# A change to a kernel

A Trainium2 kernel in Tile for eight cores. Each change is traced through the code before it is run; then its result is given, and at the end why.

## The inputs

From the reference program:

~~~python
kernel_name = 'mk_xattn_seq_d2_seqx_r4_a64215'
~~~

The reference program's inputs, by name, type and shape, before any split over the cores:

~~~text
x: bfloat16 [4, 1024, 256]
ctx_1024: bfloat16 [4, 77, 256]
fside_Bx16xSxS2_0: bfloat16 [4, 16, 1024, 77]
L0_xattn_Wq: bfloat16 [256, 256]
L0_xattn_bq: bfloat16 [256]
L0_xattn_Wk: bfloat16 [256, 256]
L0_xattn_bk: bfloat16 [256]
L0_xattn_Wv: bfloat16 [256, 256]
L0_xattn_bv: bfloat16 [256]
L0_xattn_W1: bfloat16 [256, 256]
L0_xattn_b1: bfloat16 [256]
L0_xattn_W2: bfloat16 [256, 256]
L0_xattn_b2: bfloat16 [256]
L0_xattn_W3: bfloat16 [256, 256]
L0_xattn_b3: bfloat16 [256]
L0_xattn_gamma: bfloat16 [1]
L1_xattn_wq: bfloat16 [256, 1024]
L1_xattn_bq: bfloat16 [1024]
L1_xattn_wk: bfloat16 [256, 1024]
L1_xattn_bk: bfloat16 [1024]
L1_xattn_wv: bfloat16 [256, 1024]
L1_xattn_bv: bfloat16 [1024]
L1_xattn_wo: bfloat16 [1024, 256]
L1_xattn_bo: bfloat16 [256]
L1_xattn_ln_g: bfloat16 [256]
L1_xattn_ln_b: bfloat16 [256]
~~~

## The kernel

This version passes the check below.

~~~python
import ml_dtypes
import numpy as np
import concourse.bass as bass
from concourse import mybir
from concourse.libnrt import PhysicalAddress, get_dma_mask_from_physical
BF = mybir.dt.bfloat16
F32 = mybir.dt.float32
AF = mybir.ActivationFunctionType
OP = mybir.AluOpType
AX = mybir.AxisListType
D = 256
J = 77
H = 16
NC = 10
JP = 80
CORES = 8
def input_shard_spec():
    return {
        "x": (("core_a", "core_b"), "hbm", None),
        "ctx_1024": (("core_a", "core_b"), None, None),
        "fside_Bx16xSxS2_0": (("core_a", "core_b"), None, "hbm", None),
    }
def _consts():
    p = np.arange(128)
    ident = np.eye(128, dtype=np.float32)
    ind = (p[:, None] // 8 == p[None, :] // 8).astype(np.float32)
    ones = np.ones((128, 128), np.float32)
    return np.concatenate([ident, 2 * ident, ind, ones], axis=1).astype(ml_dtypes.bfloat16)
def kernel(tc, ins, outs):
    nc = tc.nc
    out = outs[0]
    mm = nc.tensor.matmul
    V = nc.vector
    S = nc.scalar
    G = nc.gpsimd
    cst_np = _consts()
    cst_dram = nc.inline_tensor(cst_np)
    with (
        tc.tile_pool(name="w", bufs=1) as w,
        tc.tile_pool(name="ps", bufs=1, space=bass.MemoryType.PSUM) as ps,
    ):
        cst = w.tile([128, cst_np.shape[1]], BF, name="cst")
        I = cst[:, 0:128]
        I2 = cst[:, 128:256]
        IND = cst[:, 256:384]
        ONES = cst[:, 384:512]
        ctx = w.tile([J, D], BF, name="ctx")
        x_sb = w.tile([128, 4, D], BF, name="x_sb")
        Wq = w.tile([128, 2, D + 1], BF, name="Wq")
        Wk = w.tile([128, 2, D], BF, name="Wk")
        Wv = w.tile([128, 2, D], BF, name="Wv")
        Ws = [w.tile([128, 2, D], BF, name=f"W{i}") for i in (1, 2, 3)]
        rows = w.tile([1, 4096], BF, name="rows")
        braw = w.tile([128, H, 4 * J], BF, name="braw")
        bias = w.tile([128, 4, NC, H, 8], BF, name="bias")
        wq = w.tile([128, 2, 1024], BF, name="wq")
        wk = w.tile([128, 2, 1024], BF, name="wk")
        wv = w.tile([128, 2, 1024], BF, name="wv")
        wo = w.tile([128, 8, D], BF, name="wo")
        def r2(ap):
            return ap.rearrange("(c p) d -> p c d", p=128)
        x_in = ins["x"][0]
        b_in = ins["fside_Bx16xSxS2_0"][0]
        nc.sync.dma_start(out=Wk[:], in_=r2(ins["L0_xattn_Wk"]))
        S.dma_start(out=cst[:], in_=cst_dram[:, :])
        G.dma_start(out=Wq[:, :, D : D + 1], in_=ins["L0_xattn_bq"].rearrange("(c p o) -> p c o", p=128, o=1))
        nc.sync.dma_start(out=Wq[:, :, :D], in_=r2(ins["L0_xattn_Wq"]))
        S.dma_start(out=x_sb[:], in_=x_in.rearrange("(p t) d -> p t d", t=4))
        nc.sync.dma_start(out=ctx[:], in_=ins["ctx_1024"][0])
        nc.sync.dma_start(out=Wv[:], in_=r2(ins["L0_xattn_Wv"]))
        S.dma_start(out=Ws[0][:], in_=r2(ins["L0_xattn_W1"]))
        nc.sync.dma_start(out=Ws[1][:], in_=r2(ins["L0_xattn_W2"]))
        S.dma_start(out=Ws[2][:], in_=r2(ins["L0_xattn_W3"]))
        roff = {}
        off = 0
        for k, n in (
            ("L0_xattn_gamma", 1), ("L0_xattn_bv", 256), ("L0_xattn_b1", 256), ("L0_xattn_b2", 256), ("L0_xattn_b3", 256),
            ("L1_xattn_bq", 1024), ("L1_xattn_bv", 1024), ("L1_xattn_bo", 256),
            ("L1_xattn_ln_g", 256), ("L1_xattn_ln_b", 256),
        ):
            if k == "L0_xattn_bv":
                off = 256
            roff[k] = (off, n)
            G.dma_start(out=rows[0:1, off : off + n], in_=ins[k].rearrange("(o n) -> o n", o=1))
            off += n
        def row(k, a=0, n=None):
            o, m = roff[k]
            return rows[0:1, o + a : o + a + (m if n is None else n)]
        nc.sync.dma_start(out=wk[:], in_=r2(ins["L1_xattn_wk"]))
        nc.sync.dma_start(out=wq[:], in_=r2(ins["L1_xattn_wq"]))
        for g in range(2):
            hs = slice(8 * g, 8 * g + 8)
            nc.sync.dma_start(
                out=braw[:, hs, :].rearrange("p h (t j) -> p h t j", j=J),
                in_=b_in[hs].rearrange("h (p t) j -> p h t j", t=4),
            )
        nc.sync.dma_start(out=wv[:], in_=r2(ins["L1_xattn_wv"]))
        nc.sync.dma_start(out=wo[:], in_=r2(ins["L1_xattn_wo"]))
        V.memset(bias[:, :, NC - 1, :, 5:8], -30000.0)
        epsc = w.tile([128, 1], F32, name="epsc")
        V.memset(epsc[:], 1e-6)
        ev = [w.tile([128, 8, D], BF, name=f"ev{i}") for i in range(4)]
        y = [w.tile([128, D], BF, name=f"y{i}") for i in range(4)]
        for e in ev:
            G.memset(e[:], 0.0)
        kbd = w.tile([128, 8, 2, JP], BF, name="kbd")
        V.memset(kbd[:], 0.0)
        B = w.tile([128, 2, NC, 128], BF, name="B")
        Mp = w.tile([128, NC, D], BF, name="Mp")
        vbd = w.tile([128, 8, NC, 32], BF, name="vbd")
        V.memset(vbd[:], 0.0)
        def pst(shape, dt, tag="s", bufs=6):
            if tag == "a":
                tag, bufs = "s", 6
            elif tag == "s":
                bufs = 6
            return ps.tile(shape, dt, tag=tag, bufs=bufs, name=tag)
        cT_ps = pst([128, 2, 128], BF, "a", 3)
        for c in range(2):
            nc.tensor.transpose(cT_ps[:, c, :J], ctx[:, c * 128 : (c + 1) * 128], I[:J, :J])
        ctxTp = w.tile([128, 2, JP], BF, name="ctxTp")
        V.memset(ctxTp[:, :, J:], 0.0)
        V.tensor_copy(ctxTp[:, :, :J], cT_ps[:, :, :J])
        ctxT = ctxTp[:, :, :J]
        Gs = w.tile([128, 2, D + 1], BF, name="Gs")
        for m in range(2):
            g_ps = pst([128, 512], F32, "a", 3)
            for k in range(2):
                mm(g_ps[:, : D + 1], Wk[:, k, m * 128 : (m + 1) * 128], Wq[:, k, :], start=k == 0, stop=k == 1)
            S.copy(Gs[:, m, :], g_ps[:, : D + 1])
        A = w.tile([128, 2, J], BF, name="A")
        a_ps = pst([128, 3, 128], F32, "a", 3)
        for m in range(2):
            for k in range(2):
                mm(a_ps[:, m, :J], Gs[:, k, m * 128 : (m + 1) * 128], ctxT[:, k, :], start=k == 0, stop=k == 1)
        c0 = w.tile([1, J], BF, name="c0")
        for k in range(2):
            mm(a_ps[0:1, 2, :J], Gs[:, k, D : D + 1], ctxT[:, k, :], start=k == 0, stop=k == 1)
        V.tensor_copy(A[:], a_ps[:, 0:2, :J])
        V.tensor_copy(c0[:], a_ps[0:1, 2, :J])
        xT = w.tile([128, 2, 512], BF, name="xT")
        for c in range(2):
            x_ps = pst([128, 512], BF, "a", 3)
            for t in range(4):
                nc.tensor.transpose(x_ps[:, t * 128 : (t + 1) * 128], x_sb[:, t, c * 128 : (c + 1) * 128], I)
            if c == 0:
                V.tensor_copy(xT[:, c, :], x_ps[:])
            else:
                S.copy(xT[:, c, :], x_ps[:])
        e_ps = pst([128, 4, 128], F32, "a", 3)
        for t in range(4):
            for k in range(2):
                mm(e_ps[:, t, :J], xT[:, k, t * 128 : (t + 1) * 128], A[:, k, :], start=k == 0, stop=False)
            mm(e_ps[:, t, :J], ONES[0:1, :], c0[:], start=False, stop=True)
        nm0 = w.tile([128, 4], F32, name="nm0")
        V.tensor_reduce(nm0[:], e_ps[:, :, :J], axis=AX.X, op=OP.max, negate=True)
        P0 = w.tile([128, 4, J], BF, name="P0")
        l0 = w.tile([128, 4], F32, name="l0")
        r0 = w.tile([128, 4], F32, name="r0")
        for t in range(4):
            S.activation(P0[:, t, :], e_ps[:, t, :J], AF.Exp, bias=nm0[:, t : t + 1], accum_out=l0[:, t : t + 1])
        V.reciprocal(r0[:], l0[:])
        P0n = w.tile([128, 4, J], BF, name="P0n")
        V.tensor_tensor(P0n[:], P0[:], r0[:].unsqueeze(2).to_broadcast([128, 4, J]), OP.mult)
        pT_ps = pst([128, 512], BF, "a", 3)
        for t in range(4):
            nc.tensor.transpose(pT_ps[:J, t * 128 : (t + 1) * 128], P0n[:, t, :], I)
        P0T = w.tile([J, 512], BF, name="P0T")
        V.tensor_copy(P0T[:], pT_ps[:J, :])
        gb_ps = pst([128, 2, 256], F32, "a", 3)
        WsT = w.tile([128, 2, D], BF, name="WsT")
        for m in range(2):
            for o in range(2):
                for i in range(3):
                    mm(gb_ps[:, m, o * 128 : (o + 1) * 128], Ws[i][:, o, m * 128 : (m + 1) * 128], I, start=i == 0, stop=i == 2)
        S.copy(WsT[:], gb_ps[:])
        wvT_ps = pst([128, 2, D], BF, "a", 3)
        for m in range(2):
            for o in range(2):
                nc.tensor.transpose(wvT_ps[:, m, o * 128 : (o + 1) * 128], Wv[:, o, m * 128 : (m + 1) * 128], I)
        WvT = w.tile([128, 2, D], BF, name="WvT")
        V.tensor_copy(WvT[:], wvT_ps[:])
        h_ps = pst([128, 2, D], F32, "a", 3)
        for m in range(2):
            for k in range(2):
                mm(h_ps[:, m, :], Wv[:, k, m * 128 : (m + 1) * 128], WsT[:, k, :], start=k == 0, stop=k == 1)
        Hs = w.tile([128, 2, D], BF, name="Hs")
        S.copy(Hs[:], h_ps[:])
        col_ps = pst([128, 512], F32, "a", 3)
        mm(col_ps[:, 0:1], ONES[0:1, :], row("L0_xattn_gamma"), start=True, stop=True)
        for m in range(2):
            mm(col_ps[:, 1 + m : 2 + m], row("L0_xattn_bv", m * 128, 128), ONES[0:1, 0:1], start=True, stop=True)
        cols = w.tile([128, 3], F32, name="cols")
        V.tensor_copy(cols[:], col_ps[:, 0:3])
        gam = w.tile([128, 1], F32, name="gam")
        V.tensor_scalar(gam[:], cols[:, 0:1], 0.5, None, OP.mult)
        bvc = w.tile([128, 2], BF, name="bvc")
        V.tensor_copy(bvc[:], cols[:, 1:3])
        bs_ps = pst([128, 512], F32, "a", 3)
        for o in range(2):
            for k in range(2):
                mm(bs_ps[:, o : o + 1], WsT[:, k, o * 128 : (o + 1) * 128], bvc[:, k : k + 1], start=k == 0, stop=False)
            for i in (1, 2, 3):
                mm(bs_ps[:, o : o + 1], row(f"L0_xattn_b{i}", o * 128, 128), ONES[0:1, 0:1], start=False, stop=i == 3)
        bsc = w.tile([128, 2], F32, name="bsc")
        V.tensor_scalar(bsc[:], bs_ps[:, 0:2], 0.5, None, OP.mult)
        v_ps = pst([128, 2, D], F32, "a", 3)
        for k in range(2):
            mm(v_ps[:J, 0, :], ctxT[:, k, :], WvT[:, k, :], start=k == 0, stop=False)
        mm(v_ps[:J, 0, :], ONES[0:1, :J], row("L0_xattn_bv"), start=False, stop=True)
        for k in range(2):
            mm(v_ps[:J, 1, :], ctxT[:, k, :], Hs[:, k, :], start=k == 0, stop=k == 1)
        vg = w.tile([J, D], BF, name="vg")
        S.activation(vg[:], v_ps[:J, 0, :], AF.Copy, scale=gam[:J, :])
        vW = w.tile([J, D], BF, name="vW")
        V.tensor_copy(vW[:], v_ps[:J, 1, :])
        x1T = w.tile([128, 2, 512], BF, name="x1T")
        for m in range(2):
            s_ps = pst([128, 512], F32, "a", 3)
            mm(s_ps[:], vW[:, m * 128 : (m + 1) * 128], P0T[:], start=True, stop=True)
            o_ps = pst([128, 512], F32, "s", 3)
            mm(o_ps[:], vg[:, m * 128 : (m + 1) * 128], P0T[:], start=True, stop=True)
            th = w.tile([128, 512], BF, name="th", bufs=2)
            S.activation(th[:], s_ps[:], AF.Tanh, bias=bsc[:, m : m + 1], scale=0.5)
            u = w.tile([128, 512], BF, name="u", bufs=2)
            V.scalar_tensor_tensor(u[:], th[:], 1.0, o_ps[:], OP.add, OP.mult)
            V.tensor_tensor(x1T[:, m, :], u[:], xT[:, m, :], OP.add)
        for g in range(2):
            k_ps = pst([128, 4, J], F32, "a", 3)
            for q in range(4):
                hp = g * 4 + q
                for k in range(2):
                    mm(k_ps[:, q, :], wk[:, k, hp * 128 : (hp + 1) * 128], ctxT[:, k, :], start=k == 0, stop=k == 1)
            S.mul(kbd[0:64, g * 4 : g * 4 + 4, 0, :J], k_ps[0:64, :, :], 0.125)
            V.tensor_scalar(kbd[64:128, g * 4 : g * 4 + 4, 1, :J], k_ps[64:128, :, :], 0.125, None, OP.mult)
        wqT = w.tile([128, 8, D], BF, name="wqT")
        for g in range(2):
            q_ps = pst([128, 4, D], BF, "a", 3)
            for q in range(4):
                for c in range(2):
                    nc.tensor.transpose(q_ps[:, q, c * 128 : (c + 1) * 128], wq[:, c, (g * 4 + q) * 128 : (g * 4 + q + 1) * 128], I)
            if g == 0:
                V.tensor_copy(wqT[:, g * 4 : g * 4 + 4, :], q_ps[:])
            else:
                S.copy(wqT[:, g * 4 : g * 4 + 4, :], q_ps[:])
        n = 0
        for c in range(2):
            for p0 in (0, 3, 6):
                npair = min(3, 8 - p0)
                b_ps = pst([128, 3, 2, JP], F32, "s", 3)
                for i in range(npair):
                    mm(b_ps[:, i, :, :], wqT[:, p0 + i, c * 128 : (c + 1) * 128], kbd[:, p0 + i, :, :], start=True, stop=True)
                dst = B[:, c, :, 16 * p0 : 16 * (p0 + npair)].rearrange("p c (q j) -> p q c j", j=8)
                src = b_ps[:, :npair, :, :].rearrange("p a b (c j) -> p (a b) c j", j=8)
                if n % 2 == 0:
                    V.tensor_copy(dst, src)
                else:
                    S.copy(dst, src)
                n += 1
        bq_ps = pst([128, 512], F32, "a", 3)
        for p in range(8):
            mm(bq_ps[:, p : p + 1], row("L1_xattn_bq", p * 128, 128), ONES[0:1, 0:1], start=True, stop=True)
        bqr = w.tile([128, 8, 128], BF, name="bqr")
        S.activation(bqr[:], bq_ps[:, 0:8].unsqueeze(2).to_broadcast([128, 8, 128]), AF.Copy, scale=0.5)
        crep = w.tile([128, H, JP], BF, name="crep")
        for p0 in (0, 3, 6):
            npair = min(3, 8 - p0)
            c_ps = pst([128, 3, 2, JP], F32, "s", 3)
            for i in range(npair):
                mm(c_ps[:, i, :, :], bqr[:, p0 + i, :], kbd[:, p0 + i, :, :], start=True, stop=True)
            S.copy(crep[:, 2 * p0 : 2 * (p0 + npair), :], c_ps[:, :npair, :, :].rearrange("p a b j -> p (a b) j"))
        for t in range(4):
            tj = slice(t * J, t * J + 72)
            V.tensor_tensor(
                bias[:, t, 0:9, :, :].rearrange("p c h j -> p h c j"),
                braw[:, :, tj].rearrange("p h (c j) -> p h c j", j=8),
                crep[:, :, 0:72].rearrange("p h (c j) -> p h c j", j=8), OP.add,
            )
            V.tensor_tensor(bias[:, t, 9, :, 0:5], braw[:, :, t * J + 72 : t * J + J], crep[:, :, 72:J], OP.add)
        for g in range(2):
            k_ps = pst([128, 4, JP], F32, "a", 3)
            for q in range(4):
                hp = g * 4 + q
                for k in range(2):
                    mm(k_ps[:, q, :], wv[:, k, hp * 128 : (hp + 1) * 128], ctxTp[:, k, :], start=k == 0, stop=False)
                mm(k_ps[:, q, :], row("L1_xattn_bv", hp * 128, 128), ONES[0:1, :JP], start=False, stop=True)
            for par in range(2):
                for hh in range(2):
                    rs = slice(64 * hh, 64 * hh + 64)
                    co = 16 * par + 8 * hh
                    dst = vbd[rs, g * 4 + par : g * 4 + 4 : 2, :, co : co + 8].rearrange("p a c j -> p a c j")
                    src = k_ps[rs, par:4:2, :].rearrange("p a (c j) -> p a c j", j=8)
                    if hh == 0:
                        V.tensor_copy(dst, src)
                    else:
                        S.copy(dst, src)
        for c2 in range(NC // 2):
            m_ps = pst([128, 2, D], F32, "s", 3)
            for ci in range(2):
                for g in range(4):
                    for q in range(2):
                        mm(m_ps[32 * g : 32 * g + 32, ci, :], vbd[:, 2 * g + q, 2 * c2 + ci, :], wo[:, 2 * g + q, :], start=q == 0, stop=q == 1)
            if c2 % 2 == 0:
                V.tensor_copy(Mp[:, 2 * c2 : 2 * c2 + 2, :], m_ps[:])
            else:
                S.copy(Mp[:, 2 * c2 : 2 * c2 + 2, :], m_ps[:])
        ln_ps = pst([128, 512], F32, "a", 3)
        o, _ = roff["L1_xattn_ln_g"]
        mm(ln_ps[:], ONES[0:1, :], rows[0:1, o : o + 512], start=True, stop=True)
        lnp = w.tile([128, 2, D], F32, name="lnp")
        S.copy(lnp[:].rearrange("p a d -> p (a d)"), ln_ps[:])
        PT = w.tile([128, 4, NC, 128], BF, name="PT")
        PN = w.tile([128, 4, NC, 128], BF, name="PN")
        banks = ((0, 4), (4, 4), (8, 2))
        sp = {}
        lp = {}
        def tt(t):
            return slice(t * 128, t * 128 + 128)
        def scores(t):
            mx = []
            sp[t] = []
            for c0, n in banks:
                s_ps = pst([128, 4, 128], F32)
                sp[t].append(s_ps)
                for i in range(n):
                    for k in range(2):
                        mm(s_ps[:, i, :], B[:, k, c0 + i, :], x1T[:, k, tt(t)], start=k + i == 0, stop=False, skip_group_check=True)
                    mm(s_ps[:, i, :], bias[:, t, c0 + i, :, :].rearrange("p h j -> p (h j)"), I2, start=False, stop=True, skip_group_check=True)
                m = w.tile([128, 128], BF, name=f"mx{c0}", bufs=2)
                V.tensor_reduce(m[:], s_ps[:, :n, :].rearrange("p c t -> p t c"), axis=AX.X, op=OP.max)
                mx.append(m)
                if len(mx) > 1:
                    V.tensor_tensor(mx[0][:], mx[0][:], m[:], OP.max)
            return mx[0]
        def maxes(t, mx):
            mT = ps.tile([128, 128], BF, tag="l", bufs=1, name="mT")
            nc.tensor.transpose(mT[:], mx[:], I)
            nm = w.tile([128, H], BF, name="nm", bufs=2)
            V.tensor_reduce(nm[:], mT[:].rearrange("p (h j) -> p h j", j=8), axis=AX.X, op=OP.max, negate=True)
            nmx = w.tile([128, H, 8], BF, name="nmx", bufs=2)
            V.tensor_copy(nmx[:], nm[:].unsqueeze(2).to_broadcast([128, H, 8]))
            return nmx
        def exps(t, nmx):
            for b, (c0, n) in enumerate(banks):
                s_ps = sp[t][b]
                mm(
                    s_ps[:, :n, :], nmx[:].rearrange("p h j -> p (h j)"), I.unsqueeze(1).to_broadcast([128, n, 128]),
                    start=False, stop=True, skip_group_check=True,
                )
                S.activation(PT[:, t, c0 : c0 + n, :], s_ps[:, :n, :], AF.Exp)
        def sums(t):
            l_ps = ps.tile([128, 128], F32, tag="l", bufs=1, name="l_ps")
            for c in range(NC):
                mm(l_ps[:], IND, PT[:, t, c, :], start=c == 0, stop=c == NC - 1)
            R = w.tile([128, 128], BF, name="R", bufs=2)
            with nc.allow_low_precision(reason="bf16 probabilities"):
                V.reciprocal(R[:], l_ps[:])
            for c2 in range(0, NC, 5):
                V.tensor_tensor(
                    PN[:, t, c2 : c2 + 5, :], PT[:, t, c2 : c2 + 5, :],
                    R[:].unsqueeze(1).to_broadcast([128, 5, 128]), OP.mult,
                )
        def outs_(t):
            o_ps = ps.tile([128, D], F32, tag="o", bufs=1, name="o_ps")
            mm(o_ps[:], ONES[0:1, :], row("L1_xattn_bo"), start=True, stop=False)
            for k in range(2):
                mm(o_ps[:, k * 128 : (k + 1) * 128], x1T[:, k, tt(t)], I, start=False, stop=False)
            for c in range(NC):
                mm(o_ps[:], PN[:, t, c, :], Mp[:, c, :], start=False, stop=c == NC - 1)
            st = w.tile([128, 6], F32, name="st", bufs=2)
            V.bn_stats(st[:], o_ps[:])
            mv = w.tile([128, 2], F32, name="mv", bufs=2)
            V.bn_aggr(mv[:], st[:])
            lv = w.tile([128, 1], F32, name="lv", bufs=2)
            S.activation(lv[:], mv[:, 1:2], AF.Ln, bias=epsc[:])
            rstd = w.tile([128, 1], F32, name="rstd", bufs=2)
            S.activation(rstd[:], lv[:], AF.Exp, scale=-0.5)
            tmp = w.tile([128, D], F32, name="tmp", bufs=2)
            V.scalar_tensor_tensor(tmp[:], o_ps[:], mv[:, 0:1], lnp[:, 0, :], OP.subtract, OP.mult)
            V.scalar_tensor_tensor(y[t][:], tmp[:], rstd[:], lnp[:, 1, :], OP.mult, OP.add)
        ov = out.rearrange("b s d -> (b s) d").rearrange("(r p t) d -> t p r d", r=8, p=128)
        with tc.manual_schedule(engines={mybir.EngineType.PE}):
            mx = {}
            nmx = {}
            mx[0] = scores(0)
            mx[1] = scores(1)
            nmx[0] = maxes(0, mx[0])
            exps(0, nmx[0])
            nmx[1] = maxes(1, mx[1])
            sums(0)
            exps(1, nmx[1])
            for t in range(2, 4):
                mx[t] = scores(t)
                outs_(t - 2)
                sums(t - 1)
                nmx[t] = maxes(t, mx[t])
                exps(t, nmx[t])
            outs_(2)
            sums(3)
            outs_(3)
        with tc.collective(
            replica_groups=[list(range(8))], shared_outs=[e[:] for e in ev], sems=4
        ) as cc:
            for t in range(4):
                for arm in tc.SwitchCoreId([mybir.EngineType.Pool], n=128):
                    rank = arm.logical % 8
                    base = arm.logical - rank
                    if rank != 0:
                        tgt = PhysicalAddress.from_phys(_phys(base, arm), node_id=arm.node_id_4)
                        mask = get_dma_mask_from_physical(arm.pa.phys, _phys(base, arm))
                        cc.remote_dma(
                            ev[t][:, rank, :], y[t][:],
                            remote_sem=cc.sems[t], pid=tgt.pnc, routing_id=tgt.rid, dma_engine_mask=mask,
                        )
                    else:
                        if t == 0:
                            cc.wait_entry_barrier(synchronizes=[e[:] for e in ev])
                        inc = sum(
                            bin(get_dma_mask_from_physical(_phys(base + r, arm), _phys(base, arm))).count("1")
                            for r in range(1, 8)
                        )
                        cc.wait_inc(cc.sems[t], inc, acquire=[ev[t][:]])
                nc.sync.dma_start(out=ov[t][:, 0, :], in_=y[t][:])
                nc.sync.dma_start(out=ov[t][:, 1:8, :], in_=ev[t][:, 1:8, :])
def _phys(logical, arm):
    from concourse.libnrt import logical_to_physical_core_id
    return logical_to_physical_core_id(logical, arm.node_id_4, trn_type="TRN2")
~~~

## The check

Each version is built for the chip and then run in the instruction-level simulator with its race detector on. The run must end, and the outputs must be finite and agree with the reference within bounds. A version can fail by a data race, a semaphore race, a deadlock, NaN or inf, wrong values, a read of memory that it has not written, or a refusal by the build. The simulator fills memory that was never written with NaN and refuses most reads of bytes that still belong to an earlier tile. Tile gives a tile its slot at its first write; tiles of one tag take their slots in the order in which the code first writes them, while other ready work may be reordered; a deadlock over slots is found when the kernel is built.

## Change 1, to the kernel above

~~~diff
--- before.py
+++ after.py
@@ -97,24 +97,33 @@
         nc.sync.dma_start(out=wv[:], in_=r2(ins["L1_xattn_wv"]))
         nc.sync.dma_start(out=wo[:], in_=r2(ins["L1_xattn_wo"]))
         V.memset(bias[:, :, NC - 1, :, 5:8], -30000.0)
-        epsc = w.tile([128, 1], F32, name="epsc")
-        V.memset(epsc[:], 1e-6)
+        mhalf = w.tile([128, 1], F32, name="mhalf")
+        V.memset(mhalf[:], -0.5)
+        junk = w.tile([128, 512], BF, name="junk")
+        V.memset(junk[:], 0.0)
         ev = [w.tile([128, 8, D], BF, name=f"ev{i}") for i in range(4)]
         y = [w.tile([128, D], BF, name=f"y{i}") for i in range(4)]
         for e in ev:
             G.memset(e[:], 0.0)
-        kbd = w.tile([128, 8, 2, JP], BF, name="kbd")
-        V.memset(kbd[:], 0.0)
+        kbd = [w.tile([128, 4, 2, JP], BF, name=f"kbd{g}") for g in range(2)]
+        for g in range(2):
+            V.memset(kbd[g][:], 0.0)
         B = w.tile([128, 2, NC, 128], BF, name="B")
         Mp = w.tile([128, NC, D], BF, name="Mp")
-        vbd = w.tile([128, 8, NC, 32], BF, name="vbd")
-        V.memset(vbd[:], 0.0)
+        vbd = [w.tile([128, 4, NC, 32], BF, name=f"vbd{g}") for g in range(2)]
+        for g in range(2):
+            V.memset(vbd[g][:], 0.0)
         def pst(shape, dt, tag="s", bufs=6):
             if tag == "a":
                 tag, bufs = "s", 6
             elif tag == "s":
                 bufs = 6
             return ps.tile(shape, dt, tag=tag, bufs=bufs, name=tag)
+        order = tc.manual_schedule(engines={mybir.EngineType.PE})
+        order.__enter__()
+        for i in range(8):
+            wp = pst([128, 512], F32)
+            mm(wp[:], junk[:, :128], junk[:], start=True, stop=True)
         cT_ps = pst([128, 2, 128], BF, "a", 3)
         for c in range(2):
             nc.tensor.transpose(cT_ps[:, c, :J], ctx[:, c * 128 : (c + 1) * 128], I[:J, :J])
@@ -162,11 +171,6 @@
         V.reciprocal(r0[:], l0[:])
         P0n = w.tile([128, 4, J], BF, name="P0n")
         V.tensor_tensor(P0n[:], P0[:], r0[:].unsqueeze(2).to_broadcast([128, 4, J]), OP.mult)
-        pT_ps = pst([128, 512], BF, "a", 3)
-        for t in range(4):
-            nc.tensor.transpose(pT_ps[:J, t * 128 : (t + 1) * 128], P0n[:, t, :], I)
-        P0T = w.tile([J, 512], BF, name="P0T")
-        V.tensor_copy(P0T[:], pT_ps[:J, :])
         gb_ps = pst([128, 2, 256], F32, "a", 3)
         WsT = w.tile([128, 2, D], BF, name="WsT")
         for m in range(2):
@@ -214,6 +218,23 @@
         S.activation(vg[:], v_ps[:J, 0, :], AF.Copy, scale=gam[:J, :])
         vW = w.tile([J, D], BF, name="vW")
         V.tensor_copy(vW[:], v_ps[:J, 1, :])
+        pT_ps = pst([128, 512], BF, "a", 3)
+        for t in range(4):
+            nc.tensor.transpose(pT_ps[:J, t * 128 : (t + 1) * 128], P0n[:, t, :], I)
+        P0T = w.tile([J, 512], BF, name="P0T")
+        V.tensor_copy(P0T[:], pT_ps[:J, :])
+        for g in range(2):
+            k_ps = pst([128, 4, J], F32, "a", 3)
+            for q in range(4):
+                hp = g * 4 + q
+                for k in range(2):
+                    mm(k_ps[:, q, :], wk[:, k, hp * 128 : (hp + 1) * 128], ctxT[:, k, :], start=k == 0, stop=k == 1)
+            if g == 0:
+                S.mul(kbd[g][0:64, :, 0, :J], k_ps[0:64, :, :], 0.125)
+                S.mul(kbd[g][64:128, :, 1, :J], k_ps[64:128, :, :], 0.125)
+            else:
+                V.tensor_scalar(kbd[g][0:64, :, 0, :J], k_ps[0:64, :, :], 0.125, None, OP.mult)
+                V.tensor_scalar(kbd[g][64:128, :, 1, :J], k_ps[64:128, :, :], 0.125, None, OP.mult)
         x1T = w.tile([128, 2, 512], BF, name="x1T")
         for m in range(2):
             s_ps = pst([128, 512], F32, "a", 3)
@@ -225,14 +246,6 @@
             u = w.tile([128, 512], BF, name="u", bufs=2)
             V.scalar_tensor_tensor(u[:], th[:], 1.0, o_ps[:], OP.add, OP.mult)
             V.tensor_tensor(x1T[:, m, :], u[:], xT[:, m, :], OP.add)
-        for g in range(2):
-            k_ps = pst([128, 4, J], F32, "a", 3)
-            for q in range(4):
-                hp = g * 4 + q
-                for k in range(2):
-                    mm(k_ps[:, q, :], wk[:, k, hp * 128 : (hp + 1) * 128], ctxT[:, k, :], start=k == 0, stop=k == 1)
-            S.mul(kbd[0:64, g * 4 : g * 4 + 4, 0, :J], k_ps[0:64, :, :], 0.125)
-            V.tensor_scalar(kbd[64:128, g * 4 : g * 4 + 4, 1, :J], k_ps[64:128, :, :], 0.125, None, OP.mult)
         wqT = w.tile([128, 8, D], BF, name="wqT")
         for g in range(2):
             q_ps = pst([128, 4, D], BF, "a", 3)
@@ -249,7 +262,7 @@
                 npair = min(3, 8 - p0)
                 b_ps = pst([128, 3, 2, JP], F32, "s", 3)
                 for i in range(npair):
-                    mm(b_ps[:, i, :, :], wqT[:, p0 + i, c * 128 : (c + 1) * 128], kbd[:, p0 + i, :, :], start=True, stop=True)
+                    mm(b_ps[:, i, :, :], wqT[:, p0 + i, c * 128 : (c + 1) * 128], kbd[(p0 + i) // 4][:, (p0 + i) % 4, :, :], start=True, stop=True)
                 dst = B[:, c, :, 16 * p0 : 16 * (p0 + npair)].rearrange("p c (q j) -> p q c j", j=8)
                 src = b_ps[:, :npair, :, :].rearrange("p a b (c j) -> p (a b) c j", j=8)
                 if n % 2 == 0:
@@ -267,7 +280,7 @@
             npair = min(3, 8 - p0)
             c_ps = pst([128, 3, 2, JP], F32, "s", 3)
             for i in range(npair):
-                mm(c_ps[:, i, :, :], bqr[:, p0 + i, :], kbd[:, p0 + i, :, :], start=True, stop=True)
+                mm(c_ps[:, i, :, :], bqr[:, p0 + i, :], kbd[(p0 + i) // 4][:, (p0 + i) % 4, :, :], start=True, stop=True)
             S.copy(crep[:, 2 * p0 : 2 * (p0 + npair), :], c_ps[:, :npair, :, :].rearrange("p a b j -> p (a b) j"))
         for t in range(4):
             tj = slice(t * J, t * J + 72)
@@ -277,6 +290,11 @@
                 crep[:, :, 0:72].rearrange("p h (c j) -> p h c j", j=8), OP.add,
             )
             V.tensor_tensor(bias[:, t, 9, :, 0:5], braw[:, :, t * J + 72 : t * J + J], crep[:, :, 72:J], OP.add)
+        ln_ps = pst([128, 512], F32, "a", 3)
+        o, _ = roff["L1_xattn_ln_g"]
+        mm(ln_ps[:], ONES[0:1, :], rows[0:1, o : o + 512], start=True, stop=True)
+        lnp = w.tile([128, 2, D], F32, name="lnp")
+        S.copy(lnp[:].rearrange("p a d -> p (a d)"), ln_ps[:])
         for g in range(2):
             k_ps = pst([128, 4, JP], F32, "a", 3)
             for q in range(4):
@@ -288,27 +306,23 @@
                 for hh in range(2):
                     rs = slice(64 * hh, 64 * hh + 64)
                     co = 16 * par + 8 * hh
-                    dst = vbd[rs, g * 4 + par : g * 4 + 4 : 2, :, co : co + 8].rearrange("p a c j -> p a c j")
+                    dst = vbd[g][rs, par:4:2, :, co : co + 8]
                     src = k_ps[rs, par:4:2, :].rearrange("p a (c j) -> p a c j", j=8)
-                    if hh == 0:
+                    if g == 0:
                         V.tensor_copy(dst, src)
                     else:
                         S.copy(dst, src)
-        for c2 in range(NC // 2):
-            m_ps = pst([128, 2, D], F32, "s", 3)
-            for ci in range(2):
-                for g in range(4):
-                    for q in range(2):
-                        mm(m_ps[32 * g : 32 * g + 32, ci, :], vbd[:, 2 * g + q, 2 * c2 + ci, :], wo[:, 2 * g + q, :], start=q == 0, stop=q == 1)
-            if c2 % 2 == 0:
-                V.tensor_copy(Mp[:, 2 * c2 : 2 * c2 + 2, :], m_ps[:])
-            else:
-                S.copy(Mp[:, 2 * c2 : 2 * c2 + 2, :], m_ps[:])
-        ln_ps = pst([128, 512], F32, "a", 3)
-        o, _ = roff["L1_xattn_ln_g"]
-        mm(ln_ps[:], ONES[0:1, :], rows[0:1, o : o + 512], start=True, stop=True)
-        lnp = w.tile([128, 2, D], F32, name="lnp")
-        S.copy(lnp[:].rearrange("p a d -> p (a d)"), ln_ps[:])
+        def value_chunks(lo, hi):
+            for c2 in range(lo, hi):
+                m_ps = pst([128, 2, D], F32, "s", 3)
+                for ci in range(2):
+                    for g in range(4):
+                        for q in range(2):
+                            mm(m_ps[32 * g : 32 * g + 32, ci, :], vbd[g // 2][:, (2 * g + q) % 4, 2 * c2 + ci, :], wo[:, 2 * g + q, :], start=q == 0, stop=q == 1)
+                if c2 % 2 == 0:
+                    V.tensor_copy(Mp[:, 2 * c2 : 2 * c2 + 2, :], m_ps[:])
+                else:
+                    S.copy(Mp[:, 2 * c2 : 2 * c2 + 2, :], m_ps[:])
         PT = w.tile([128, 4, NC, 128], BF, name="PT")
         PN = w.tile([128, 4, NC, 128], BF, name="PN")
         banks = ((0, 4), (4, 4), (8, 2))
@@ -371,24 +385,26 @@
             V.bn_stats(st[:], o_ps[:])
             mv = w.tile([128, 2], F32, name="mv", bufs=2)
             V.bn_aggr(mv[:], st[:])
-            lv = w.tile([128, 1], F32, name="lv", bufs=2)
-            S.activation(lv[:], mv[:, 1:2], AF.Ln, bias=epsc[:])
             rstd = w.tile([128, 1], F32, name="rstd", bufs=2)
-            S.activation(rstd[:], lv[:], AF.Exp, scale=-0.5)
+            V.tensor_scalar(rstd[:], mv[:, 1:2], 1e-6, None, OP.add)
+            G.tensor_tensor(rstd[:], rstd[:], mhalf[:], OP.pow)
             tmp = w.tile([128, D], F32, name="tmp", bufs=2)
             V.scalar_tensor_tensor(tmp[:], o_ps[:], mv[:, 0:1], lnp[:, 0, :], OP.subtract, OP.mult)
             V.scalar_tensor_tensor(y[t][:], tmp[:], rstd[:], lnp[:, 1, :], OP.mult, OP.add)
         ov = out.rearrange("b s d -> (b s) d").rearrange("(r p t) d -> t p r d", r=8, p=128)
-        with tc.manual_schedule(engines={mybir.EngineType.PE}):
+        if True:
             mx = {}
             nmx = {}
             mx[0] = scores(0)
             mx[1] = scores(1)
             nmx[0] = maxes(0, mx[0])
+            value_chunks(0, 2)
             exps(0, nmx[0])
             nmx[1] = maxes(1, mx[1])
+            value_chunks(2, 4)
+            exps(1, nmx[1])
             sums(0)
-            exps(1, nmx[1])
+            value_chunks(4, 5)
             for t in range(2, 4):
                 mx[t] = scores(t)
                 outs_(t - 2)
@@ -398,6 +414,7 @@
             outs_(2)
             sums(3)
             outs_(3)
+        order.__exit__(None, None, None)
         with tc.collective(
             replica_groups=[list(range(8))], shared_outs=[e[:] for e in ev], sems=4
         ) as cc:
~~~

### Trace

1. Hunks in order.
   - Hunk 1: `epsc` is replaced by `mhalf` [128,1] F32 filled with -0.5. `junk` [128,512] BF is added and zeroed. `kbd` and `vbd` each become a list of two tiles with 4 pair entries. `order = tc.manual_schedule(engines={PE})` is entered before the first PE instruction. Eight warm-up matmuls write `wp` tiles of PSUM tag "s".
   - Hunks 2 and 3: the `pT_ps` block moves after `vW`. The k projection moves up to follow it and fills `kbd[g]`, with ScalarE for g=0 and VectorE for g=1.
   - Hunk 4: the old k projection is removed.
   - Hunks 5 and 6: `kbd` indices become `kbd[(p0 + i) // 4][:, (p0 + i) % 4, :, :]`.
   - Hunk 7: `ln_ps` and `lnp` move before the v projection.
   - Hunk 8: `vbd[g]` is written by group. The Mp loop becomes `value_chunks(lo, hi)`, tag "s".
   - Hunk 9: `rstd` comes from a VectorE add and a GpSimd pow. `value_chunks` calls go between scores, maxes and exps, and `exps(1)` now precedes `sums(0)`.
   - Hunk 10: `order.__exit__` comes before the collective.

2. Warm-up: do the eight `wp` tiles hold slots? Each is written by `mm(wp[:], junk[:, :128], junk[:], start=True, stop=True)` and never read. `pst` gives tag "s", 6 slots, one 2 KiB bank each (512 F32). A tile is released once its accessors are done, and the only accessor is its matmul, so trip 7 takes the slot of trip 1. `junk` is written by `V.memset(junk[:], 0.0)`, so the operands are finite. No hold remains.

3. Split `kbd`: do indices and writers agree? Each `kbd[g]` is zeroed whole. For g=0 ScalarE writes rows 0:64 plane 0 and rows 64:128 plane 1 from the same rows of `k_ps`. Pair p0+i=0 reads `kbd[0][:,0]`, pair 3 reads `kbd[0][:,3]`, pair 4 reads `kbd[1][:,0]`, and pair 7 reads `kbd[1][:,3]`. In the producer hp = 4g+q lands at `kbd[g][:, q]`, so the maps match. `k_ps` [128,4,77] F32 is 1232 bytes, inside one bank.

4. Split `vbd`: writer `vbd[g][rs, par:4:2, :, co : co + 8]` against reader `vbd[g // 2][:, (2 * g + q) % 4, ...]`. For reader g=3, q=1 the pair is 7: tile 1, index 3. In the writer pair 7 is g=1, q=3, par=1, with slice 1:4:2 covering 1 and 3. Reader g=0, q=0 gives tile 0, index 0. The zero background comes from the memsets. The destination has dims p, a, c, j and the source has the same four. This agrees.

5. Moved blocks: is anything read before it is written? `P0n` is written before `pT_ps`, and `P0T` is written before `x1T` uses it. `wk` has its DMA at the top. `lnp` reads `rows[0:1, o : o + 512]`, loaded by the GpSimd DMAs; `o` is set on the line above its use. `Mp` is now written by the `value_chunks` calls, all before the first `outs_(0)` at t=2, with chunks 0-1, 2-3 and 4 covering all NC // 2 = 5. No gap in the data.

6. `rstd`: VectorE writes var + 1e-6 in F32, and GpSimd raises it to `mhalf` = -0.5, both operands in SBUF. The result is 1/sqrt(var+eps), the same quantity as exp(-0.5 ln). GpSimd touches no PSUM here. Whether a pow on GpSimd `tensor_tensor` is accepted, the Trainium skill does not say. The printed lines show no refusal, so a small doubt stays.

7. Tag "s" in the attention phase: how many slots are held when `value_chunks(0, 2)` runs? PSUM has 8 banks per partition, and the pool uses 6 for "s", 1 for "l" and 1 for "o", so no spare bank exists. By hand:
   - `scores(0)` runs `for c0, n in banks:` over (0,4), (4,4), (8,2), giving three `pst([128, 4, 128], F32)` tiles of 2 KiB: 3 slots.
   - `scores(1)`: three more, 6 slots in total.
   - `maxes(0, mx[0])`: tag "l", no "s" slot.
   - `value_chunks(0, 2)`: c2=0 asks for `m_ps = pst([128, 2, D], F32, "s", 3)`, a seventh tile.

   Earlier "s" tiles, such as the last `k_ps`, have all their accessors before this point and can be released. The six score tiles cannot yet be.

8. When are the score tiles of t=0 released? `sp[t].append(s_ps)` keeps them for `exps`, whose accessors are `mm(s_ps[:, :n, :], nmx[:]...)` on PE and then `S.activation(PT[:, t, c0 : c0 + n, :], s_ps[:, :n, :], AF.Exp)`. A release depends on all accessors, so `sp[0][0]` is free only after the matmul and activation of `exps(0, nmx[0])`. The tiles of t=1 need `exps(1, nmx[1])`, later still.

9. Can `exps(0)` overtake the chunk? The code order is `nmx[0] = maxes(0, mx[0])`, `value_chunks(0, 2)`, `exps(0, nmx[0])`. All these matmuls are on PE, and `order` covers PE from the warm-up until `order.__exit__`. The block is named for a manual schedule of that engine, so PE takes the instructions in written order. The first matmul of c2=0, `mm(m_ps[32 * g : ...])`, waits for a slot; the slot waits for the `exps(0)` matmul; that matmul stands behind the chunk's matmuls on PE. This is a cycle, on every schedule that keeps the PE order.

10. Is there another source of a slot? `value_chunks` asks for "s", and `pst` sets bufs=6 for both names, "a" and "s". The "l" and "o" tags are separate. The score tiles are all first-written before `m_ps`, both by PE order and by the order of first writes within a tag, so neither t=0 nor t=1 can be postponed to leave room. In the earlier form the order was `scores(0)`, `scores(1)`, `maxes(0)`, `exps(0)` with the Mp loop before `scores(0)`, so no seventh tile was asked for before `exps(0)`. The cycle stands.

11. Remaining places. `value_chunks(2, 4)`, after `exps(0)`, would find three slots freed by t=0. `value_chunks(4, 5)` comes after both exps. The order `exps(1)` then `sums(0)` uses tag "l" only as mT(0), mT(1), l_ps(0), each consumed before the next needs the slot. These add no second cycle. On the early part under PE order, at most a few "s" tiles are live at once (`s_ps` and `o_ps` in the x1T loop), and none awaits a later PE write across six others.

12. Weighing. The data maps, splits and moves close. The one open doubt is the GpSimd pow, a possible build refusal that no printed line supports. The slot cycle at `value_chunks(0, 2)` is certain: six score tiles fill tag "s", and their release lies behind the seventh tile's matmuls on PE. Slot deadlocks are found when the kernel is built. Forecast: the build should stop with a deadlock over the "s" slots.

Verdict before the run: it deadlocks (chance of passing: 3 in 100).

### Result

The version deadlocked.

~~~text
concourse.bass_interp.DeadlockException: Deadlock detected!
Tile s_573 (needed by I-574, InstMatmult from kernel.py::321) is waiting for a slot of tag 's' (without tag= or offset=, a tile's tag is its name) of pool 'ps' (bufs=6); all of that tag's slots are held by s_485, s_500, s_516, s_526, s_541, s_557.
If the tiles on a line above must be live at the same time, raise bufs= for their tag or give some of them another tag.
Core 0, ins I-575, InstMatmult from kernel.py::321 deadlocked waiting for instruction I-574, InstMatmult from kernel.py::321 to start in instruction I-575
Core 0, ins I-576, InstMatmult from kernel.py::321 deadlocked waiting for instruction I-575, InstMatmult from kernel.py::321 to start in instruction I-576
Core 0, ins I-580, InstMatmult from kernel.py::321 deadlocked waiting for instruction I-575, InstMatmult from kernels/tile_own_7
~~~

## Trying a fix

Steps 7 to 9 found this. `s_573` is the seventh tile, `m_ps` of `value_chunks(0, 2)`; the six held ones, `s_485` to `s_557`, are the score tiles. The repair must put the `exps(0, nmx[0])` matmuls ahead on PE; no bank is spare for a seventh slot.

~~~diff
--- before.py
+++ after.py
@@ -399,6 +399,6 @@
             mx[1] = scores(1)
             nmx[0] = maxes(0, mx[0])
+            exps(0, nmx[0])
             value_chunks(0, 2)
-            exps(0, nmx[0])
             nmx[1] = maxes(1, mx[1])
             value_chunks(2, 4)
~~~

`exps(0, nmx[0])` releases three score tiles, so both chunk calls before `exps(1, nmx[1])` find three slots, and the last chunk finds six. `Mp` is still complete before `outs_(0)`, and PSUM stays at 6 + 1 + 1 banks. The swap adds no tile and no data hazard. What remains is a fault that the deadlock may have hidden, chiefly the GpSimd `OP.pow` or its value, or the long PE order; that doubt is small. Chance of passing: 91 in 100.

The patched version passed the check.

The run confirms that the swap cures the fault for the check, and that the check accepts `OP.pow` on GpSimd; the patched version was not run on a chip. The swap gives up chunks 0 and 1 as PE work between `maxes(0, mx[0])` and `exps(0, nmx[0])`. "The repair must put" is too strong: by the code, `m_ps` could instead take tag "o", unused before `outs_(0)`.

## Why change 1 failed

The rule comes from the code and the message: a tile waits for a free slot of its tag, and a slot is free only after the last accessor of its tile, here the matmul and the `S.activation` in `exps`. In the first passing kernel the Mp loop stood before `scores(0)`, so no "s" tile was asked for between the six score tiles and `exps(0)`.

On a chip. The build stops while the instructions are being ordered, so no program exists and nothing reaches a chip.

The trace in hindsight. Steps 7 to 9 decided it and hold. Step 9 inferred PE order from the name `manual_schedule`; no printed line of the message shows the `exps(0)` matmul, but the deadlock bears the order out, since an `exps(0)` free to go first would have released slots. Step 6 left open whether `OP.pow` on GpSimd is accepted: the patched version keeps that line and passes. The warm-up tiles and the split `kbd` and `vbd` maps of steps 2 to 4 stand unchanged in the patched version. Step 11 found no second cycle, and the passing run, with `m_ps` still on tag "s" for all five chunks, agrees.

To carry over. When a block that allocates from a tag is moved between the writes and the last accesses of other tiles of that tag, count the tag's live tiles at that point. If they hold all its slots, check that the release which the next tile waits for does not itself depend on work ordered behind that tile's first write, as by a fixed engine order.
